# A change to a kernel

A Trainium2 kernel in raw Bass. Each change is traced through the code before it is run; then its result is given, and at the end why.

## The inputs

From the reference program:

~~~python
kernel_name = 'mk_lm_tower_d1_tok_ids768_r4_bd8a55'
~~~

The reference program's inputs, by name, type and shape:

~~~text
x: int32 [16, 128]
itok_BS_0_15: int32 [16, 128]
itok_BS_0_3: int32 [16, 128]
itok_BS_0_9999: int32 [16, 128]
itok_BS_0_2047: int32 [16, 128]
fside_BS_age_tau: float32 [16, 128]
fside_BS_delays_tau: float32 [16, 128]
L0_tok_word_table: float32 [8000, 192]
L0_tok_modalities_table: float32 [16, 192]
L0_tok_seg_table: float32 [4, 192]
L0_tok_npi_table: float32 [2500, 192]
L0_tok_posi_table: float32 [512, 192]
L0_tok_age_w: float32 [1, 191]
L0_tok_age_b: float32 [191]
L0_tok_age_w0: float32 [1, 1]
L0_tok_age_b0: float32 [1]
L0_tok_delay_w: float32 [1, 191]
L0_tok_delay_b: float32 [191]
L0_tok_delay_w0: float32 [1, 1]
L0_tok_delay_b0: float32 [1]
L0_tok_ln_gamma: float32 [192]
L0_tok_ln_beta: float32 [192]
L0_attn_qkv_w: float32 [576, 192]
L0_attn_qkv_b: float32 [576]
L0_attn_proj_w: float32 [192, 192]
L0_attn_proj_b: float32 [192]
L0_attn_q_norm_w: float32 [16]
L0_attn_k_norm_w: float32 [16]
L0_ffn_ln_w: float32 [192]
L0_ffn_w_router: float32 [192, 16]
L0_ffn_wi: float32 [16, 192, 768]
L0_ffn_wo: float32 [16, 768, 192]
~~~

## The kernel

This version passes the check below. Parts that the changes do not touch are left out, as marked.

~~~python
from contextlib import ExitStack
import concourse.bass as bass
from concourse import mybir
F32 = mybir.dt.float32
BF16 = mybir.dt.bfloat16
I32 = mybir.dt.int32
U32 = mybir.dt.uint32
ALU = mybir.AluOpType
ACT = mybir.ActivationFunctionType
AX = mybir.AxisListType.X
P = 128
NSEQ = 16
D = 192
HALF = D // 2
HEADS = 12
HD = D // HEADS
GROUPS = 3
CHUNKS = HEADS // GROUPS
HPAD = 32
NE = 16
# ... lines 21 to 24 left out
BT = P // 2
# ... lines 26 to 29 left out
WI_COLS = FF + WI2
WO_COLS = FC * D
WCOL = WI_COLS + WO_COLS
REST = (slice(D2, P), slice(0, D2))
REST_D = (slice(P, D), slice(0, D2))
GW = GROUPS * HPAD
MODAL_V, SEG_V, WORD_V, NPI_V, POS_V = 16, 4, 8000, 2500, 512
T2V = D - 1
NPAIR = NSEQ // 2
NBLK = NSEQ * P // BT + NE
NTILE = NBLK // 2
ROW = 2 * D + 1
BIG = float(1 << 20)
# ... lines 43 to 51 stand in the diff
WCOL_SPARE = 3072
ARENA_SPARE = 384
def tower_kernel(nc, t, out):
    assert NBLK == 48 and NTILE == 24
    ctx = ExitStack()
    with ctx:
        def sb(name, shape, dt=F32):
            return ctx.enter_context(nc.sbuf_tensor(name, shape, dt))
        sems = {}
        def sem(name):
            if name not in sems:
                sems[name] = ctx.enter_context(nc.semaphore("s_" + name))
            return sems[name]
        weights = sb("weights", [P, NE * WCOL])
        w_by_expert = weights[:, :].rearrange("p (e c) -> p e c", e=NE)
        shared = sb("shared", [P, SHARED])
        def carver(ap, start, end):
            at = [start]
            def carve(cols):
                a = at[0]
                at[0] += cols
                assert at[0] <= end, (at[0], end)
                return ap[:, a:a + cols]
            return carve
# ... lines 76 to 83 stand in the diff
        qk_pad = [arena(2 * HEADS * HPAD) for _ in range(2)]
        kT = [arena(CHUNKS * P) for _ in range(2)]
        qT = [arena(CHUNKS * P) for _ in range(2)]
        arena(WCOL_SPARE)
        v_aug = [arena(HEADS * HPAD) for _ in range(2)]
        h_all = arena(NSEQ * D)
# ... lines 90 to 96 stand in the diff
        share_a(4 * WCOL - 4992 - HEADS * HPAD)
        row = [share_a(ROW) for _ in range(2)]
        h1 = [share_a(D) for _ in range(2)]
        x2 = [share_a(D) for _ in range(2)]
        o_sb = [share_a(D) for _ in range(2)]
        hid = share_b(FF)
        hidT = share_b(FC * P)
        res = [share_b(D) for _ in range(2)]
        gT = share_b(2 * P)
        grow = [share_b(ROW) for _ in range(4)]
        ident = sb("ident", [P, P])
        identb = sb("identb", [P, 3, P], BF16)
# ... lines 109 to 118 stand in the diff
        wrapped = shared[:, 2 * D + 5 * NSEQ:2 * D + 10 * NSEQ].rearrange("p (k n) -> p k n", k=5)
        qk_norm = sb("qk_norm", [GW, 2])
        qk_scale = sb("qk_scale", [GW, 1])
        mhalf = sb("mhalf", [P, 2])
        expert_iota = sb("expert_iota", [P, NE])
        token_iota = sb("token_iota", [P, NSEQ])
        pair_small = sb("small", [P, 2, 160])
        small = [pair_small[:, u, :] for u in range(2)]
# ... lines 127 to 142 stand in the diff
        blk_col = sb("blk_col", [P, NTILE], I32)
        blk_entry = sb("blk_entry", [P, NTILE], I32)
        blk_token = sb("blk_token", [P, NTILE], I32)
        half_pos = sb("half_pos", [P, 1])
        low_half = sb("low_half", [P, 1])
        oidx = [sb(f"oidx{u}", [P, 1], I32) for u in range(2)]
        psum = [ctx.enter_context(nc.psum_tensor(f"psum{u}", [P, 4, 512], F32)) for u in range(2)]
        psum_s = [psum[u][:, 0:3, :] for u in range(2)]
        psum_m = [psum[u][:, 3, :] for u in range(2)]
        def cols(tile, start, n):
            return tile[:, start:start + n]
        def both(start):
            return pair_small[:, :, start]
        STATS, MV, RSTD1, MV2, RSTD2, MV3, RSTD3, SSQ, RSTDN = 0, 8, 10, 12, 14, 16, 18, 20, 22
        NMR1, NMR2, NMR3, STATS3, RSUM, TOP, NEGTOP, EXPS, ZSUM, ONEH, SCR = 24, 25, 26, 28, 72, 84, 92, 93, 109, 110, 126
        TOPF, PRIO, BASE, KEEP, DEST, SPLITNO = 144, 145, 146, 147, 148, 149
        pair_dram = nc.dram_tensor("pair_rows", [MODAL_V * SEG_V, D], F32).ap()
        rows = nc.dram_tensor("token_rows", [NSEQ * P, ROW], F32).ap()
        lists = nc.dram_tensor("expert_lists", [BT * NLISTS, 1], I32).ap()
        def freed(eng, semaphore, value):
            if not isinstance(value, int) or value > 0:
                eng.wait_ge(semaphore, value)
        def seqs(i):
            return [(u, 2 * i + u) for u in range(2)]
# ... lines 167 to 177 stand in the diff
        N_CONST = 6
        LG = 0
        block = ctx.enter_context(nc.Block())
        @block.sync
        def _(sp):
            def load(name, dst, src):
                sp.dma_start(dst, src).then_inc(sem(name), 16)
# ... lines 185 to 191 stand in the diff
            load("const", wqkv[0:HALF, 0, :], t["qkv_wT"][0:HALF, :])
            load("const", wqkv[0:HALF + 1, 1, :], t["qkv_wT"][HALF:D + 1, :])
            load("const", wproj[0:HALF, 0, :], t["proj_wT"][0:HALF, :])
            load("const", wproj[0:HALF + 1, 1, :], t["proj_wT"][HALF:D + 1, :])
            load("const", wrout[:, :, :], t["w_router"].rearrange("(k p) f -> p k f", p=HALF))
            load("const", qk_norm[:, :], t["qk_norm"])
            sp.wait_ge(sem("zeroed"), 1)
            load("lists0", lists.rearrange("(p q) o -> p (q o)", p=P), no_token)
            def load_expert(e):
                loaded = sem(f"weights{e}")
                for b in range(2):
                    f = slice(b * WI2, (b + 1) * WI2)
                    sp.dma_start(w_by_expert[:, e, f], t["wi"][e][b * D2:b * D2 + P, f]).then_inc(loaded, 16)
# ... lines 205 to 208 left out
            def load_expert_at(e):
                at = e * WCOL
                for b in range(2):
                    f = slice(b * WI2, (b + 1) * WI2)
                    sp.dma_start(weights[:, bass.ds(at + b * WI2, WI2)],
                                 t["wi"][bass.ds(e, 1), b * D2:b * D2 + P, f].rearrange("o p f -> p (o f)")).then_inc(sem("weights"), 16)
                    sp.dma_start(weights[REST[b], bass.ds(at + FF, WI2)],
                                 t["wi"][bass.ds(e, 1), REST_D[b], f].rearrange("o p f -> p (o f)")).then_inc(sem("weights"), 16)
                sp.dma_start(weights[:, bass.ds(at + WI_COLS, WO_COLS)].rearrange("p (k f) -> p k f", k=FC),
                             t["wo"][bass.ds(e, 1), :, :].rearrange("o (k p) f -> p (o k) f", p=P)).then_inc(sem("weights"), 16)
            def store_and_load(i, experts):
                for u, n in seqs(i):
                    sp.wait_ge(sem("out0"), n + 1)
                    sp.dma_start(out[bass.ds(n * P, P), :], x2[u]).then_inc(sem("out_plain"), 16)
                    sp.dma_start(rows[bass.ds(n * P, P), :], row[u]).then_inc(sem("out_plain"), 16)
                for e in experts:
                    load_expert_at(e)
            sp.wait_ge(sem("xn"), 2)
            for e in range(EARLY):
# ... lines 228 to 234 stand in the diff
            for e in range(ARENA_FIRST + 1, NE - 2):
                load_expert(e)
            sp.wait_ge(sem("p_logit"), NSEQ)
            load_expert(NE - 2)
            load_expert(NE - 1)
            sp.wait_ge(sem("out_plain"), 32 * (NSEQ - 2))
            sp.wait_ge(sem("rows_last"), 32)
            sp.wait_ge(sem("out_last"), 32)
            sp.wait_ge(sem("scattered0"), 16 * (NTILE // 2))
# ... lines 244 to 258 stand in the diff
            nc.gpsimd.affine_select(out=ident[:, :], in_=ident[:, :], compare_op=ALU.not_equal, fill=1.0,
                                    base=0, pattern=[[-1, P]], channel_multiplier=1).then_inc(sem("ident"), 1)
            nc.gpsimd.affine_select(out=identb[:, 2, :], in_=identb[:, 2, :], compare_op=ALU.is_equal, fill=0.0,
                                    base=0, pattern=[[-1, P]], channel_multiplier=1).then_inc(sem("ident"), 1)
            nc.gpsimd.affine_select(out=identb[:, 0, :], in_=identb[:, 0, :], compare_op=ALU.is_ge, fill=0.0,
                                    base=0, pattern=[[1, P]], channel_multiplier=-1).then_inc(sem("ident"), 1)
            nc.gpsimd.memset(mhalf[:, :], -0.5).then_inc(sem("g"), 1)
            nc.gpsimd.iota(expert_iota[:, :], [[1, NE]], base=0, channel_multiplier=0,
                           allow_small_or_imprecise_dtypes=True).then_inc(sem("ident"), 1)
            nc.gpsimd.iota(token_iota[:, :], [[P, NSEQ]], base=0, channel_multiplier=1,
                           allow_small_or_imprecise_dtypes=True).then_inc(sem("ident"), 1)
            nc.gpsimd.iota(list_edge[:, :], [[BT, SPLIT]], base=BT, channel_multiplier=0,
                           allow_small_or_imprecise_dtypes=True).then_inc(sem("ident"), 1)
# ... lines 272 to 321 stand in the diff
                ).then_inc(sem("listed"), 16)
            def turn_pair(i):
                if live(i):
                    power(i, (MV3 + 1, RSTD3), "var3", "rstd3")
                    power(i, (SSQ, RSTDN), "ssq_e", "rstdn")
                    for u, n in seqs(i):
# ... lines 328 to 342 stand in the diff
                    enlist(i, 0)
                    enlist(i, 1)
                if live(i + 3):
# ... lines 346 to 352 stand in the diff
                G.indirect_dma_start(
                    out=blk_token[:, q:q + 1], out_offset=None, in_=lists,
                    in_offset=bass.IndirectOffsetOnAxis(ap=blk_entry[:, q:q + 1], axis=0),
                ).then_inc(sem(f"blk_token{q % 4}"), 16)
            def gather_rows(q):
                pool.wait_ge(sem(f"blk_token{q % 4}"), 16 * (q // 4 + 1))
                G.indirect_dma_start(
                    out=grow[q % 4], out_offset=None, in_=rows,
                    in_offset=bass.IndirectOffsetOnAxis(ap=blk_token[:, q:q + 1], axis=0),
# ... lines 362 to 370 left out
            pool.wait_ge(sem("out_plain"), 32 * (NSEQ - 2))
# ... lines 372 to 383 left out
                scatter(q)
        @block.scalar
        def _(act):
# ... lines 387 to 402 stand in the diff
                    freed(act, sem("p_xT"), 2 * i)
                    normalize(xn[u], h_all[:, bass.ds((n + 1) * D - D, D)], u, RSTD2, NMR2).then_inc(sem("xn"), 1)
            def turn_x(i, u):
                act.wait_ge(sem("p_xT"), 2 * i + u + 1)
                S.copy(xT[u][0:HALF, :], psum_s[u][0:HALF, 2, 0:2 * P]).then_inc(sem("xT"), 1)
            def squared(i, u):
                act.wait_ge(sem("p_qkv"), 2 * i + u + 1)
                freed(act, sem("ssqk0"), 2 * i)
                S.activation(squares[u], psum_s[u][:, 0, 0:2 * D], ACT.Square).then_inc(sem("sq"), 1)
            def values(i, u):
                n = 2 * i + u
                act.wait_ge(sem("p_qkv"), n + 1)
                freed(act, sem("p_pv"), n - 1 if not isinstance(i, int) or i else 0)
                S.copy(v_aug[u].rearrange("p (h d) -> p h d", d=HPAD)[:, :, 0:HD],
                       psum_s[u][:, 1, 0:D].rearrange("p (h d) -> p h d", d=HD)).then_inc(sem("v"), 1)
            def copy_pv(i, u):
                act.wait_ge(sem("p_pv"), 2 * i + u + 1)
                S.copy(pvT[u], psum_m[u][:, 0:HEADS * HPAD]).then_inc(sem("pvT"), 1)
# ... lines 421 to 432 left out
            def exp_logits(i):
                for u, n in seqs(i):
                    act.wait_ge(sem("negtop"), i + 1)
                    act.wait_ge(sem("topi"), n + 1)
                    S.activation(cols(small[u], EXPS, NE), psum_m[u][:, LG:LG + NE], ACT.Exp,
                                 bias=cols(small[u], NEGTOP, 1), accum_out=cols(small[u], ZSUM, 1)).then_inc(sem("zsum"), 1)
            def exp_scores(i, u):
                act.wait_ge(sem("p_sT"), 2 * i + u + 1)
                S.activation(probsT[u], psum_s[u].rearrange("p b c -> p (b c)"), ACT.Exp).then_inc(sem("probs"), 1)
            def turn_o(i, u):
                act.wait_ge(sem("p_oT"), 2 * i + u + 1)
                S.copy(oT[u][0:HALF, :], psum_m[u][0:HALF, 2 * P:4 * P]).then_inc(sem("oT"), 1)
            def third_norm(i):
                for u, n in seqs(i):
                    act.wait_ge(sem("nmr3"), i + 1)
                    freed(act, sem("out_plain"), 64 * i)
                    normalize(x2[u], h1[u], u, RSTD3, NMR3).then_inc(sem("x2"), 1)
            def row_square(i):
                for u, n in seqs(i):
                    act.wait_ge(sem("x2"), n + 1)
                    S.activation(o_sb[u], x2[u], ACT.Square, accum_out=cols(small[u], SSQ + 1, 1)).then_inc(sem("ssq"), 1)
# ... lines 454 to 470 stand in the diff
                    copy_pv(i, 1)
                    turn_o(i, 0)
                    turn_o(i, 1)
                if live(i + 1):
                    values(i + 1, 1)
                    if isinstance(i, int) and i == -1:
                        act.wait_ge(sem("qk_scale"), 1)
                    turn_qk(i + 1, 0)
                    turn_qk(i + 1, 1)
                if live(i + 2):
                    attn_in(i + 2)
                if live(i):
                    third_norm(i)
                    row_square(i)
                if live(i + 1):
                    turn_guard(i + 1, 0)
                    if isinstance(i, int) and i == -1:
                        act.wait_ge(sem("lists0"), 16)
                    exp_scores(i + 1, 0)
                    turn_guard(i + 1, 1)
                if live(i):
                    turn_n(i, 0)
                    turn_n(i, 1)
                if live(i + 2):
                    turn_x(i + 2, 0)
                if live(i + 1):
# ... lines 497 to 503 stand in the diff
                act.wait_ge(sem("b_gT"), q + 1)
                S.copy(gT, psum[0][:, 2, 0:2 * P]).then_inc(sem("gT"), 1)
            def relu(q):
                act.wait_ge(sem("b_hid"), q + 1)
                S.activation(hid.rearrange("p (b c) -> p b c", b=2), hid_ps, ACT.Relu).then_inc(sem("hid"), 1)
            def turn_hid(q):
                act.wait_ge(sem("b_hidT"), q + 1)
                S.copy(hidT, hidT_ps).then_inc(sem("hidT"), 1)
            for u, n in seqs(NPAIR - 1):
                act.wait_ge(sem("base"), n + 1)
                act.wait_ge(sem("normed"), n + 1)
                act.wait_ge(sem("rp"), n + 1)
# ... lines 516 to 528 left out
                    relu(q + 1)
        @block.vector
        def _(dve):
# ... lines 532 to 537 stand in the diff
                V.memset(v_aug[u].rearrange("p (h d) -> p h d", d=HPAD)[:, :, HD:HD + 1], 1.0).then_inc(sem("ones"), 1)
# ... lines 539 to 544 stand in the diff
                V.tensor_scalar(wrapped[:, k, :], rawid[:, k, :], 0.0, float(rows), ALU.is_lt, ALU.mult).then_inc(sem("wrap"), 1)
            for k, rows in tables:
                dve.wait_ge(sem("wrap"), k + 1)
                V.tensor_tensor(wrapped[:, k, :], wrapped[:, k, :], rawid[:, k, :], ALU.add).then_inc(sem("wrap"), 1)
            for k, rows in tables:
                dve.wait_ge(sem("wrap"), len(tables) + k + 1)
                V.tensor_scalar(wrapped[:, k, :], wrapped[:, k, :], 0.0, float(rows - 1), ALU.max, ALU.min).then_inc(sem("wrap"), 1)
            dve.wait_ge(sem("wrap"), 3 * len(tables))
            V.tensor_copy(ids[:, :, 0:3], wrapped[:, 0:3, :].rearrange("p k n -> p n k")).then_inc(sem("ids"), 1)
            V.scalar_tensor_tensor(ids[:, :, 3], wrapped[:, 3, :], float(SEG_V), wrapped[:, 4, :], ALU.mult, ALU.add).then_inc(sem("ids"), 1)
            dve.wait_ge(sem("pair_parts"), 32)
            V.tensor_tensor(pair_table[:, 0:D], pair_table[:, 0:D], pair_table[:, D:2 * D], ALU.add).then_inc(sem("pair_sum"), 1)
            for u in range(2):
# ... lines 558 to 603 stand in the diff
                    dve.wait_ge(sem("stats" + tag), n + 1)
                    V.bn_aggr(cols(small[u], mv_at, 2), cols(small[u], stats_at, 6)).then_inc(sem("mv" + tag), 1)
                v = both(mv_at + 1)
                dve.wait_ge(sem("mv" + tag), 2 * i + 2)
                V.tensor_scalar(v, v, eps, None, ALU.add).then_inc(sem(made), 1)
            def shift(i, mv_at, rstd_at, nmr_at, tag):
                dve.wait_ge(sem("rstd" + tag), i + 1)
                V.scalar_tensor_tensor(both(nmr_at), both(mv_at), -1.0, both(rstd_at),
# ... lines 612 to 628 stand in the diff
                    V.tensor_reduce(ms_qk[:, u, :], squares[u].rearrange("p (h d) -> p h d", d=HD), AX, ALU.add).then_inc(sem("ssqk0"), 1)
                v, y, w = (x[:, :, :].rearrange("p u h -> p (u h)") for x in (ms_qk, rs_qk, nr_qk))
                dve.wait_ge(sem("ssqk0"), 2 * i + 2)
                V.tensor_scalar(v, v, 1.0 / HD, RMS_EPS, ALU.mult, ALU.add).then_inc(sem("ssqk"), 1)
                dve.wait_ge(sem("ssqk"), i + 1)
                V.tensor_scalar(y.bitcast(I32), v.bitcast(I32), -0.5, RSQRT_BITS, ALU.mult, ALU.add).then_inc(sem("guess"), 1)
                dve.wait_ge(sem("guess"), i + 1)
                for k in range(3):
                    V.scalar_tensor_tensor(w, y, -0.5, y, ALU.mult, ALU.mult).then_inc(sem("newton"), 1)
                    dve.wait_ge(sem("newton"), 9 * i + 3 * k + 1)
                    V.tensor_tensor(w, w, v, ALU.mult).then_inc(sem("newton"), 1)
                    dve.wait_ge(sem("newton"), 9 * i + 3 * k + 2)
                    V.scalar_tensor_tensor(y, w, 1.5, y, ALU.add, ALU.mult).then_inc(sem("newton"), 1)
                    dve.wait_ge(sem("newton"), 9 * i + 3 * k + 3)
                for u, n in seqs(i):
                    V.tensor_tensor(qk_pad[u].rearrange("p (h d) -> p h d", d=HPAD)[:, :, 0:HD],
                                    psum_s[u][:, 0, 0:2 * D].rearrange("p (h d) -> p h d", d=HD),
                                    rs_qk[:, u, :].unsqueeze(2).broadcast_to([P, 2 * HEADS, HD]), ALU.mult).then_inc(sem("qk"), 1)
# ... lines 647 to 664 left out
                    freed(dve, sem("base"), 2 * i)
# ... lines 666 to 696 left out
            def place(i):
# ... lines 698 to 700 left out
                    V.reciprocal(row[u][:, 2 * D:2 * D + 1], cols(s, ZSUM, 1)).then_inc(sem("rp"), 1)
# ... lines 702 to 724 left out
                V.scalar_tensor_tensor(both(DEST), both(SPLITNO), 1.0 - BT * NLISTS, both(DEST), ALU.mult, ALU.add).then_inc(sem("dest3"), 1)
                dve.wait_ge(sem("dest3"), i + 1)
                V.scalar_tensor_tensor(both(DEST), both(TOPF), float(SPLIT), both(DEST), ALU.mult, ALU.add).then_inc(sem("dest4"), 1)
                dve.wait_ge(sem("dest4"), i + 1)
                dve.wait_ge(sem("tokcol"), 2 * i + 2)
                V.tensor_scalar(slots[:, :], both(DEST), float(NLISTS), None, ALU.subtract).then_inc(sem("dest"), 1)
            def turn_pair(i):
                if live(i):
                    residual(i)
                    variance(i, lambda u, n: h1[u], "h1", "var3", STATS3, MV3, NORM_EPS, "3")
                if live(i + 2):
                    shift(i + 2, MV2, RSTD2, NMR2, "2")
                if live(i):
                    shift(i, MV3, RSTD3, NMR3, "3")
                if live(i + 1):
                    if isinstance(i, int) and i == -1:
                        dve.wait_ge(sem("zeros"), 4)
                    guard(i + 1, 0)
                    guard(i + 1, 1)
# ... lines 744 to 761 stand in the diff
                        dve.wait_ge(sem("const"), 16 * N_CONST)
                        V.scalar_tensor_tensor(qk_scale[:, :], qk_norm[:, 0:1], HD ** -0.5, qk_norm[:, 1:2], ALU.mult, ALU.mult).then_inc(sem("qk_scale"), 1)
                        dve.wait_ge(sem("zeros"), 2)
                    head_norm(i + 2)
                if live(i + 1):
# ... lines 767 to 776 stand in the diff
                ins.then_inc(sem("plan"), 1)
                dve.wait_ge(sem("plan"), steps[0])
            dve.wait_ge(sem("total"), NSEQ + 1)
            dve.wait_ge(sem("halves"), 3)
            big, big2 = (shared[:, 4608 + 512 * k:4608 + 512 * k + NTILE * NE].rearrange("p (j e) -> p j e", e=NE) for k in range(2))
            nb, cum, ones = (cols(plan, a, NE) for a in (16, 32, 48))
# ... lines 783 to 823 left out
            dve.wait_ge(sem("weights"), 80 * ARENA_FIRST)
# ... lines 825 to 845 left out
        def _(pe):
            T = nc.tensor
# ... lines 848 to 864 left out
            def turn_qk(i, u):
                n = 2 * i + u
                pe.wait_ge(sem("qk"), n + 1)
                for c in range(CHUNKS):
                    last = T.transpose(psum_s[u][0:GW, 2, c * P:(c + 1) * P], k_pad(u)[:, c * GW:(c + 1) * GW], ident[:, :])
                last.then_inc(sem("p_kT"), 1)
                pe.wait_ge(sem("v"), n + 1)
                for c in range(CHUNKS):
                    last = T.transpose(psum_s[u][0:GW, 1, c * P:(c + 1) * P], qk_pad[u][:, c * GW:(c + 1) * GW], ident[:, :])
                last.then_inc(sem("p_qT0"), 1)
            def guard_scores(i, u):
# ... lines 876 to 878 left out
                for h in range(HEADS):
                    c, g = divmod(h, GROUPS)
                    rows_ = slice(g * HPAD, g * HPAD + HD)
                    last = T.matmul(psum_s[u][:, g, c * P:(c + 1) * P], qT[u][rows_, c * P:(c + 1) * P],
# ... lines 883 to 895 left out
            def subtract_guard(i, u):
                pe.wait_ge(sem("guardT"), 2 * i + u + 1)
                for h in range(HEADS):
                    c, g = divmod(h, GROUPS)
                    at, rows_ = g * HPAD + c, slice(g * HPAD, g * HPAD + CHUNKS)
                    last = T.matmul(psum_s[u][:, g, c * P:(c + 1) * P], identb[rows_, 2, at:at + 1].broadcast_to([CHUNKS, P]),
                                    guardT[u][rows_, :], start=False, stop=c == CHUNKS - 1)
                last.then_inc(sem("p_sT"), 1)
            def attend(i, u):
                pe.wait_ge(sem("probs"), 2 * i + u + 1)
                freed(pe, sem("total"), 2 * i + 1 if not isinstance(i, int) or i else 0)
                for h in range(HEADS):
                    c, g = divmod(h, P // HPAD)
                    at = (h % GROUPS * CHUNKS + h // GROUPS) * P
                    last = T.matmul(psum_m[u][g * HPAD:(g + 1) * HPAD, c * P:(c + 1) * P], v_aug[u][:, h * HPAD:(h + 1) * HPAD],
                                    probsT[u][:, at:at + P], start=True, stop=True)
                last.then_inc(sem("p_pv"), 1)
            def turn_pv(i, u):
                pe.wait_ge(sem("pvT"), 2 * i + u + 1)
                for c in range(HEADS * HPAD // P):
                    last = T.transpose(psum_m[u][:, c * P:(c + 1) * P], pvT[u][:, c * P:(c + 1) * P], ident[:, :])
# ... lines 917 to 939 left out
            def turn_pair(i):
                if live(i):
                    attend(i, 0)
                    attend(i, 1)
                    turn_pv(i, 0)
                    turn_pv(i, 1)
                if live(i + 1):
                    turn_qk(i + 1, 0)
                if live(i):
                    turn_o(i, 0)
                    turn_o(i, 1)
                    project(i, 0)
                    project(i, 1)
                if live(i + 1):
                    turn_qk(i + 1, 1)
                    guard_scores(i + 1, 0)
                    guard_scores(i + 1, 1)
                    turn_guard(i + 1, 0)
                    scores_T(i + 1, 0)
                    subtract_guard(i + 1, 0)
                    turn_guard(i + 1, 1)
                    scores_T(i + 1, 1)
                if live(i):
                    turn_n(i, 0)
                    turn_n(i, 1)
                if live(i + 2):
                    turn_x(i + 2, 0)
                if live(i + 1):
                    subtract_guard(i + 1, 1)
                if live(i):
                    logits(i, 0)
                    logits(i, 1)
                if live(i + 2):
                    qkv(i + 2, 0)
                    turn_x(i + 2, 1)
                if live(i):
                    places(i, 0)
# ... lines 977 to 983 stand in the diff
            hid_ps = psum[0][:, 0:2, 0:WI2]
            hidT_ps = psum[1][:, 0:2, :].rearrange("p b c -> p (b c)")[:, 0:FC * P]
            def turn_rows(q):
                pe.wait_ge(sem(f"rows{q % 4}"), 16 * (q // 4 + 1))
                g, to = grow[q % 4], psum[0][:, 2, :]
                T.transpose(to[:, 0:P], g[:, 0:P], ident[:, :])
                T.transpose(to[:, P:2 * P], g[:, D2:D], ident[:, :]).then_inc(sem("b_gT"), 1)
            def hidden(q):
# ... lines 992 to 997 left out
                for b in range(2):
                    for k in range(2):
                        at = (1 - b) * P + k * BT
                        last = T.matmul(hid_ps[k * BT:(k + 1) * BT, b, :], gT[REST[b], at:at + BT],
                                        w_now[q % 2][k][REST[b], FF:WI_COLS], start=False, stop=True)
                last.then_inc(sem("b_hid"), 1)
            def turn_hid(q):
                pe.wait_ge(sem("hid"), q + 1)
                for c in range(FC):
                    last = T.transpose(hidT_ps[:, c * P:(c + 1) * P], hid[:, c * P:(c + 1) * P], ident[:, :])
                last.then_inc(sem("b_hidT"), 1)
            def output(q):
# ... lines 1010 to 1012 left out
                for c in range(FC):
                    for k in range(2):
                        last = T.matmul(psum[q % 2][k * BT:(k + 1) * BT, 3, 0:D], hidT[:, c * P + k * BT:c * P + (k + 1) * BT],
                                        w_now[q % 2][k][:, WI_COLS + c * D:WI_COLS + (c + 1) * D], start=c == 0, stop=c == FC - 1)
                last.then_inc(sem("b_y"), 1)
# ... lines 1018 to 1026 left out
def kernel(**inputs):
    import numpy as np
    import concourse.bacc as bacc
    from concourse.bass_utils import run_bass_kernel_spmd
    a = {k: np.asarray(v) for k, v in inputs.items()}
    tok = "L0_tok_"
    ids = [a["x"], a["itok_BS_0_9999"], a["itok_BS_0_2047"], a["itok_BS_0_15"], a["itok_BS_0_3"]]
# ... lines 1034 to 1050 stand in the diff
        "w_router": a["L0_ffn_w_router"],
        "wi": a["L0_ffn_wi"],
        "wo": a["L0_ffn_wo"],
    }
    arrays = {"in_" + k: np.ascontiguousarray(v) for k, v in arrays.items()}
# ... lines 1056 to 1062 left out
~~~

## The check

Each version is built for the chip and then run in the instruction-level simulator with its race detector on. The run must end, and the outputs must be finite and agree with the reference within bounds. A version can fail by a data race, a semaphore race, a deadlock, NaN or inf, wrong values, a read of memory that it has not written, or a refusal by the build. The simulator fills memory that was never written with NaN and refuses most reads of bytes that still belong to an earlier tile.

## Change 1, to the kernel above

~~~diff
--- before.py
+++ after.py
@@ -43,9 +43,8 @@
 RSQRT_BITS = 1597463007.0
 ROUND = 12582912.0
 TWO_PI = 6.283185307179586
-TWO_PI_HI = 6.28125
-TWO_PI_LO = TWO_PI - TWO_PI_HI
-PI_BELOW = 3.1415925
+TWO_PI_BELOW = 6.283185
+WAVE = 4
 LN_EPS, NORM_EPS, RMS_EPS = 1e-12, 1e-5, 1e-6
 SHARED = 13188
 ARENA_FIRST = 9
@@ -76,8 +75,6 @@
         arena = carver(weights, ARENA_FIRST * WCOL + ARENA_SPARE, NE * WCOL)
         share_a = carver(shared, 0, SHARED)
         share_b = carver(shared, 0, SHARED)
-        terms = [arena(6 * D) for _ in range(2)]
-        turns = [arena(2 * D) for _ in range(2)]
         xn = [arena(D) for _ in range(2)]
         xT = [arena(2 * P) for _ in range(2)]
         squares = [arena(2 * D) for _ in range(2)]
@@ -90,7 +87,9 @@
         oT = [arena(2 * P) for _ in range(2)]
         pvT = [share_a(HEADS * HPAD) for _ in range(2)]
         nT = oT
-        probsT = [share_a(HEADS * P) for _ in range(2)]
+        probs_pair = share_a(2 * HEADS * P)
+        probsT = [probs_pair[:, u * HEADS * P:(u + 1) * HEADS * P] for u in range(2)]
+        waves = [x.rearrange("p (n f) -> p n f", n=WAVE) for x in probsT]
         wqkv = share_a(2 * 3 * D)[0:HALF + 1, :].rearrange("p (k f) -> p k f", k=2)
         wproj = share_a(2 * D)[0:HALF + 1, :].rearrange("p (k f) -> p k f", k=2)
         w_now = [[share_b(WCOL) for _ in range(2)] for _ in range(2)]
@@ -109,10 +108,10 @@
         guard16 = [sb(f"guard16{u}", [P, GW], BF16) for u in range(2)]
         guardT = [sb(f"guardT{u}", [GW, P], BF16) for u in range(2)]
         wrout = sb("wrout", [HALF, 2, NE])
-        vectors = sb("vectors", [P, 7, D])
-        t2v_w, t2v_b = vectors[:, 0:2, :], vectors[:, 2:4, :]
-        gamma_bc, beta_bc, lnw_bc = (vectors[:, k, :] for k in (4, 5, 6))
-        tau = sb("tau", [P, 2, NSEQ])
+        vectors = sb("vectors", [P, 3, D])
+        gamma_bc, beta_bc, lnw_bc = (vectors[:, k, :] for k in range(3))
+        tau_rows = arena(NSEQ * P)[0:4, :]
+        time_w = sb("time_w", [4, 2 * D + 1])
         ids = sb("ids", [P, NSEQ, 4], I32)
         pair_table = shared[0:MODAL_V * SEG_V, 0:2 * D]
         rawid = shared[:, 2 * D:2 * D + 5 * NSEQ].bitcast(I32).rearrange("p (k n) -> p k n", k=5)
@@ -127,16 +126,16 @@
         ms_qk = sb("ms_qk", [P, 2, 2 * HEADS])
         rs_qk = sb("rs_qk", [P, 2, 2 * HEADS])
         nr_qk = sb("nr_qk", [P, 2, 2 * HEADS])
-        idx4 = [sb(f"idx4{u}", [P, 4], I32) for u in range(2)]
         slots = sb("slot_i", [P, 2], I32)
         slot_i = [slots[:, u:u + 1] for u in range(2)]
         tops = sb("top_i", [P, 2, 8], U32)
         top_i = [tops[:, u, :] for u in range(2)]
         onehot16 = [sb(f"onehot16{u}", [P, NE], BF16) for u in range(2)]
         total = sb("total", [P, NE])
-        no_token = shared[:, 1152:1152 + P].bitcast(I32)
+        no_token = shared[:, 560:560 + P].bitcast(I32)
         tok_col = [sb(f"tok_col{u}", [P, 1], I32) for u in range(2)]
         list_edge = sb("list_edge", [P, SPLIT])
+        round_up = sb("round_up", [P, 1])
         plan = shared[:, 5888:6288]
         blk_idx = sb("blk_idx", [P, NTILE])
         blk_pen = sb("blk_pen", [P, NTILE])
@@ -167,11 +166,7 @@
         def live(i):
             return not isinstance(i, int) or 0 <= i < NPAIR
         def phase_a(eng, ahead, turn):
-            for i in range(-ahead, 1):
-                turn(i)
-            with eng.Fori(1, NPAIR - ahead) as i:
-                turn(i)
-            for i in range(NPAIR - ahead, NPAIR):
+            for i in range(-ahead, NPAIR):
                 turn(i)
         EARLY = 3
         assert ARENA_FIRST - EARLY == NPAIR - 2
@@ -185,7 +180,8 @@
             load("raw_ids", rawid[:, :, :], t["ids"].rearrange("k p n -> p k n"))
             load("pair_parts", pair_table[:, 0:D], t["modal_table"].unsqueeze(1).broadcast_to([MODAL_V, SEG_V, D]))
             load("pair_parts", pair_table[:, D:2 * D], t["seg_table"].unsqueeze(0).broadcast_to([MODAL_V, SEG_V, D]))
-            load("vectors", tau[:, :, :], t["taus"].rearrange("k p n -> p k n"))
+            load("time", tau_rows[2:4, :], t["taus"])
+            load("time", time_w[:, :], t["time_w"])
             load("vectors", vectors[:, :, :], t["vectors"].partition_broadcast(P))
             sp.wait_ge(sem("pair_sum"), 1)
             load("pair_stored", pair_dram, pair_table[:, 0:D])
@@ -228,7 +224,6 @@
                 load_expert_at(e)
             with sp.Fori(0, ARENA_FIRST - EARLY) as i:
                 store_and_load(i, [i + EARLY])
-            sp.wait_ge(sem("summed"), NSEQ)
             load_expert(ARENA_FIRST)
             store_and_load(NPAIR - 2, [])
             sp.wait_ge(sem("p_sT"), NSEQ)
@@ -244,15 +239,6 @@
             sp.wait_ge(sem("scattered1"), 16 * (NTILE // 2))
         @block.gpsimd
         def _(pool):
-            turn = {name: pool.alloc_register("turn_" + name) for name in ("idx4", "rp", "dest")}
-            for name, first in (("idx4", 11), ("rp", 3), ("dest", 2)):
-                pool.reg_mov(turn[name], first)
-            def arrived(name, value):
-                if isinstance(value, int):
-                    pool.wait_ge(sem(name), value)
-                else:
-                    pool.wait_ge(sem(name), turn[name])
-                    pool.reg_add(turn[name], turn[name], 1)
             nc.gpsimd.memset(ident[:, :], 0.0).then_inc(sem("g"), 1)
             nc.gpsimd.memset(identb[:, :, :], 1.0).then_inc(sem("g"), 1)
             pool.wait_ge(sem("g"), 2)
@@ -272,50 +258,38 @@
             nc.gpsimd.iota(blk_idx[:, :], [[2, NTILE]], base=0, channel_multiplier=0,
                            allow_small_or_imprecise_dtypes=True).then_inc(sem("ident"), 1)
             G = nc.gpsimd
-            def gather_tables(i, u, part):
-                n = 2 * i + u
-                if part == 0:
-                    freed(pool, sem("summed"), 2 * i)
-                    G.tensor_copy(idx4[u][:, :], ids[:, bass.ds(n, 1), :].rearrange("p a k -> p (a k)")).then_inc(sem("idx4"), 1)
-                    arrived("idx4", n + 1)
+            def gather_tables(i, parts):
                 tables = (t["word_table"], t["npi_table"], t["posi_table"], pair_dram)
-                for k in (2 * part, 2 * part + 1):
-                    if k == 3 and isinstance(i, int) and n == 0:
-                        pool.wait_ge(sem("pair_stored"), 16)
-                    G.indirect_dma_start(
-                        out=terms[u][:, k * D:(k + 1) * D], out_offset=None, in_=tables[k],
-                        in_offset=bass.IndirectOffsetOnAxis(ap=idx4[u][:, k:k + 1], axis=0),
-                    ).then_inc(sem(f"gathered{u}"), 16)
+                for k in parts:
+                    for u, n in seqs(i):
+                        if k == 0:
+                            pool.wait_ge(sem("timed"), n // WAVE + 1)
+                        else:
+                            pool.wait_ge(sem(f"gathered{u}"), 64 * i + 16 * k)
+                        if k == 3 and n == 0:
+                            pool.wait_ge(sem("pair_stored"), 16)
+                        G.indirect_dma_start(
+                            out=h_all[:, n * D:(n + 1) * D], out_offset=None, in_=tables[k],
+                            in_offset=bass.IndirectOffsetOnAxis(ap=ids[:, n, k:k + 1], axis=0),
+                            compute_op=ALU.add,
+                        ).then_inc(sem(f"gathered{u}"), 16)
             def power(i, src, made, done):
                 pool.wait_ge(sem(made), i + 1)
                 G.tensor_tensor(both(src[1]), both(src[0]), mhalf[:, :], ALU.pow).then_inc(sem(done), 1)
             def embed(i):
                 power(i, (MV + 1, RSTD1), "var1", "rstd1")
-            def scale_shift(i):
-                if isinstance(i, int) and i == 0:
-                    pool.wait_ge(sem("vectors"), 32)
-                for u, n in seqs(i):
-                    h = h_all[:, bass.ds(n * D, D)]
-                    pool.wait_ge(sem("ident"), 7)
-                    pool.wait_ge(sem("ln1a"), n + 1)
-                    G.tensor_tensor(h, h, gamma_bc, ALU.mult).then_inc(sem("ln1b"), 1)
-                for u, n in seqs(i):
-                    h = h_all[:, bass.ds(n * D, D)]
-                    pool.wait_ge(sem("ident"), 7)
-                    pool.wait_ge(sem("ln1b"), n + 1)
-                    G.tensor_tensor(h, h, beta_bc, ALU.add).then_inc(sem("h"), 1)
             def unrouted(i, u):
                 n = 2 * i + u
-                pool.wait_ge(sem("base"), n + 1 if isinstance(i, int) else turn["rp"])
-                arrived("rp", n + 1)
+                pool.wait_ge(sem("base"), n + 1)
+                pool.wait_ge(sem("rp"), n + 1)
                 G.tensor_scalar(x2[u], row[u][:, 0:D], row[u][:, 2 * D:2 * D + 1], None, ALU.mult).then_inc(sem("rp_n"), 1)
                 pool.wait_ge(sem("rp_n"), n + 1)
                 G.tensor_tensor(x2[u], x2[u], row[u][:, D:2 * D], ALU.add).then_inc(sem("out0"), 1)
             def enlist(i, u):
                 if u == 0:
-                    if isinstance(i, int) and i == 0:
+                    if i == 0:
                         pool.wait_ge(sem("lists0"), 16)
-                    arrived("dest", i + 1)
+                    pool.wait_ge(sem("dest"), i + 1)
                 G.indirect_dma_start(
                     out=lists, out_offset=bass.IndirectOffsetOnAxis(ap=slot_i[u], axis=0),
                     in_=tok_col[u][:, :], in_offset=None, bounds_check=BT * NLISTS - 1, oob_is_err=False,
@@ -328,15 +302,11 @@
                         pool.wait_ge(sem("x2"), n + 1)
                         G.tensor_tensor(row[u][:, D:2 * D], x2[u], h1[u], ALU.add).then_inc(sem("base"), 1)
                 if live(i + 4):
-                    gather_tables(i + 4, 0, 0)
+                    gather_tables(i + 4, (0, 1))
                 if live(i + 3):
                     embed(i + 3)
                 if live(i + 4):
-                    gather_tables(i + 4, 1, 0)
-                    gather_tables(i + 4, 0, 1)
-                    gather_tables(i + 4, 1, 1)
-                if live(i + 3):
-                    scale_shift(i + 3)
+                    gather_tables(i + 4, (2, 3))
                 if live(i):
                     unrouted(i, 0)
                     unrouted(i, 1)
@@ -346,7 +316,8 @@
                     power(i + 3, (MV2 + 1, RSTD2), "var2", "rstd2")
             pool.wait_ge(sem("g"), 3)
             pool.wait_ge(sem("ids"), 2)
-            phase_a(pool, 4, turn_pair)
+            for i in range(-4, NPAIR):
+                turn_pair(i)
             pool.wait_ge(sem("listed"), 16 * NSEQ)
             def list_tile(q):
                 pool.wait_ge(sem("blk_entry"), 1)
@@ -387,16 +358,13 @@
             S = nc.scalar
             def normalize(dst, src, u, rstd, nmr):
                 return S.activation(dst, src, ACT.Identity, scale=cols(small[u], rstd, 1), bias=cols(small[u], nmr, 1))
-            def sines(i, u):
-                r = turns[u].rearrange("p (k d) -> p k d", k=2)
-                a = terms[u][:, 4 * D:6 * D].rearrange("p (k d) -> p k d", k=2)
-                act.wait_ge(sem("reduced"), 2 * i + u + 1)
-                S.activation(a[:, :, 0:T2V], r[:, :, 0:T2V], ACT.Sin).then_inc(sem("sin"), 1)
-            def ln1(i):
-                for u, n in seqs(i):
-                    h = h_all[:, bass.ds(n * D, D)]
-                    act.wait_ge(sem("nmr1"), i + 1)
-                    normalize(h, h, u, RSTD1, NMR1).then_inc(sem("ln1a"), 1)
+            def sines(w):
+                act.wait_ge(sem("p_time"), w + 1)
+                freed(act, sem("timed"), w - 1)
+                S.activation(waves[w % 2], psum[w % 2][:, :, 0:2 * D], ACT.Identity, bias=round_up[:, 0:1]).then_inc(sem("rounded"), 1)
+            def sines_on(w):
+                act.wait_ge(sem("fraction"), w + 1)
+                S.activation(waves[w % 2], waves[w % 2], ACT.Sin, scale=TWO_PI_BELOW).then_inc(sem("sin"), 1)
             def attn_in(i):
                 for u, n in seqs(i):
                     act.wait_ge(sem("nmr2"), i + 1)
@@ -454,17 +422,9 @@
             def turn_pair(i):
                 if live(i + 1):
                     turn_x(i + 1, 1)
-                if live(i + 3):
-                    sines(i + 3, 0)
                 if live(i + 1):
                     squared(i + 1, 0)
-                if live(i + 3):
-                    sines(i + 3, 1)
-                if live(i + 1):
                     squared(i + 1, 1)
-                if live(i + 2):
-                    ln1(i + 2)
-                if live(i + 1):
                     values(i + 1, 0)
                 if live(i):
                     copy_pv(i, 0)
@@ -497,7 +457,13 @@
                     exp_scores(i + 1, 1)
                 if live(i):
                     exp_logits(i)
-            phase_a(act, 3, turn_pair)
+            act.wait_ge(sem("round_up"), 1)
+            for w in range(NSEQ // WAVE):
+                sines(w)
+                if w:
+                    sines_on(w - 1)
+            sines_on(NSEQ // WAVE - 1)
+            phase_a(act, 2, turn_pair)
             hid_ps = psum[0][:, 0:2, 0:WI2]
             hidT_ps = psum[1][:, 0:2, :].rearrange("p b c -> p (b c)")[:, 0:FC * P]
             def turn_rows(q):
@@ -532,6 +498,8 @@
             V = nc.vector
             logit_turn = dve.alloc_register("turn_logit")
             dve.reg_mov(logit_turn, 3)
+            V.memset(round_up[:, :], ROUND).then_inc(sem("round_up"), 1)
+            V.memset(tau_rows[0:2, :], 1.0).then_inc(sem("tau_ones"), 1)
             for u in range(2):
                 for tile in (xT[u], oT[u]):
                     V.memset(tile[HALF:HALF + 1, :], 1.0).then_inc(sem("ones"), 1)
@@ -539,6 +507,8 @@
                 V.memset(v_aug[u].rearrange("p (h d) -> p h d", d=HPAD)[:, :, HD + 1:HPAD], 0.0).then_inc(sem("ones"), 1)
             V.memset(no_token, 0).then_inc(sem("zeroed"), 1)
             V.memset(total[:, :], 0.0).then_inc(sem("total"), 1)
+            dve.wait_ge(sem("time"), 32)
+            V.tensor_scalar(time_w[:, 0:2 * D], time_w[:, 0:2 * D], 1.0 / TWO_PI, None, ALU.mult).then_inc(sem("time_w"), 1)
             dve.wait_ge(sem("raw_ids"), 16)
             tables = list(enumerate((WORD_V, NPI_V, POS_V, MODAL_V, SEG_V)))
             for k, rows in tables:
@@ -558,46 +528,28 @@
                 V.memset(qk_pad[u], 0.0).then_inc(sem("zeros"), 1)
             for u in range(2):
                 V.memset(guard16[u][:, :], 0.0).then_inc(sem("zeros"), 1)
-            dve.wait_ge(sem("vectors"), 32)
+            dve.wait_ge(sem("vectors"), 16)
             dve.wait_ge(sem("ident"), 7)
             V.tensor_scalar(low_half[:, :], token_iota[:, 0:1], float(BT), None, ALU.is_ge).then_inc(sem("halves"), 1)
             dve.wait_ge(sem("halves"), 1)
             V.scalar_tensor_tensor(half_pos[:, :], low_half[:, :], -float(BT), token_iota[:, 0:1], ALU.mult, ALU.add).then_inc(sem("halves"), 1)
             V.tensor_scalar(blk_idx[:, :], blk_idx[:, :], low_half[:, 0:1], None, ALU.add).then_inc(sem("halves"), 1)
-            def reduce_args(i):
-                a = [terms[u][:, 4 * D:6 * D].rearrange("p (k d) -> p k d", k=2) for u in range(2)]
-                for u, n in seqs(i):
-                    freed(dve, sem("summed"), 2 * i)
-                    for k in range(2):
-                        V.scalar_tensor_tensor(a[u][:, k, :], t2v_w[:, k, :], tau[:, k, bass.ds(n, 1)], t2v_b[:, k, :],
-                                               ALU.mult, ALU.add).then_inc(sem("arg"), 1)
-                r = [turns[u].rearrange("p (k d) -> p k d", k=2) for u in range(2)]
-                for u, n in seqs(i):
-                    dve.wait_ge(sem("arg"), 2 * n + 2)
-                    freed(dve, sem("sin"), 2 * i)
-                    V.tensor_scalar(r[u], a[u], 1.0 / TWO_PI, ROUND, ALU.mult, ALU.add).then_inc(sem("turn0"), 1)
-                for u, n in seqs(i):
-                    dve.wait_ge(sem("turn0"), n + 1)
-                    V.tensor_scalar(r[u], r[u], ROUND, None, ALU.subtract).then_inc(sem("turn1"), 1)
-            def reduce_args_on(i):
-                a = [terms[u][:, 4 * D:6 * D].rearrange("p (k d) -> p k d", k=2) for u in range(2)]
-                r = [turns[u].rearrange("p (k d) -> p k d", k=2) for u in range(2)]
-                for u, n in seqs(i):
-                    x = a[u][:, :, 0:T2V]
-                    dve.wait_ge(sem("turn1"), n + 1)
-                    V.scalar_tensor_tensor(x, r[u][:, :, 0:T2V], -TWO_PI_HI, x, ALU.mult, ALU.add).then_inc(sem("turn2"), 1)
-                for u, n in seqs(i):
-                    x, y = a[u][:, :, 0:T2V], r[u][:, :, 0:T2V]
-                    dve.wait_ge(sem("turn2"), n + 1)
-                    V.scalar_tensor_tensor(y, y, -TWO_PI_LO, x, ALU.mult, ALU.add).then_inc(sem("turn3"), 1)
-                for u, n in seqs(i):
-                    y = r[u][:, :, 0:T2V]
-                    dve.wait_ge(sem("turn3"), n + 1)
-                    V.tensor_scalar(y, y, PI_BELOW, -PI_BELOW, ALU.min, ALU.max).then_inc(sem("reduced"), 1)
+            def fraction(w):
+                dve.wait_ge(sem("rounded"), w + 1)
+                t0 = psum[w % 2][:, :, 0:2 * D]
+                V.scalar_tensor_tensor(waves[w % 2], waves[w % 2], ROUND, t0, ALU.subtract, ALU.subtract, reverse1=True).then_inc(sem("fraction"), 1)
+            def add_times(w):
+                h = h_all[:, w * WAVE * D:(w + 1) * WAVE * D].rearrange("p (n d) -> p n d", n=WAVE)
+                dve.wait_ge(sem("fraction"), w + 1)
+                V.tensor_copy(h[:, :, T2V:D], psum[w % 2][:, :, 2 * D:2 * D + 1]).then_inc(sem("linear"), 1)
+                dve.wait_ge(sem("sin"), w + 1)
+                x = waves[w % 2]
+                V.tensor_tensor(h[:, :, 0:T2V], x[:, :, 0:T2V], x[:, :, D:D + T2V], ALU.add).then_inc(sem("timed"), 1)
             def variance(i, src, source, made, stats_at, mv_at, eps, tag):
                 for u, n in seqs(i):
                     dve.wait_ge(sem("ident"), 7)
-                    dve.wait_ge(sem(source), n + 1)
+                    if source:
+                        dve.wait_ge(sem(source), n + 1)
                     V.bn_stats(cols(small[u], stats_at, 6), src(u, n)).then_inc(sem("stats" + tag), 1)
                 for u, n in seqs(i):
                     dve.wait_ge(sem("ident"), 7)
@@ -612,17 +564,20 @@
                                        ALU.mult, ALU.mult).then_inc(sem("nmr" + tag), 1)
             def h_of(u, n):
                 return h_all[:, bass.ds(n * D, D)]
-            def sum_terms(i):
-                for u, n in seqs(i):
-                    dve.wait_ge(sem("sin"), n + 1)
+            def embed_stats(i):
+                for u, n in seqs(i):
                     dve.wait_ge(sem(f"gathered{u}"), 64 * (i + 1))
-                    V.tensor_tensor(terms[u][:, 0:3 * D], terms[u][:, 0:3 * D], terms[u][:, 3 * D:6 * D], ALU.add).then_inc(sem("added0"), 1)
-                for u, n in seqs(i):
-                    dve.wait_ge(sem("added0"), n + 1)
-                    V.tensor_tensor(terms[u][:, 0:D], terms[u][:, 0:D], terms[u][:, D:2 * D], ALU.add).then_inc(sem("added1"), 1)
-                for u, n in seqs(i):
-                    dve.wait_ge(sem("added1"), n + 1)
-                    V.tensor_tensor(h_of(u, n), terms[u][:, 0:D], terms[u][:, 2 * D:3 * D], ALU.add).then_inc(sem("summed"), 1)
+                variance(i, h_of, None, "var1", STATS, MV, LN_EPS, "1")
+                for u, n in seqs(i):
+                    h = h_of(u, n)
+                    dve.wait_ge(sem("mv1"), 2 * i + u + 1)
+                    V.scalar_tensor_tensor(h, h, cols(small[u], MV, 1), gamma_bc, ALU.subtract, ALU.mult).then_inc(sem("centred"), 1)
+            def embed_done(i):
+                for u, n in seqs(i):
+                    h = h_of(u, n)
+                    dve.wait_ge(sem("rstd1"), i + 1)
+                    dve.wait_ge(sem("centred"), n + 1)
+                    V.scalar_tensor_tensor(h, h, cols(small[u], RSTD1, 1), beta_bc, ALU.mult, ALU.add).then_inc(sem("h"), 1)
             def head_norm(i):
                 for u, n in seqs(i):
                     dve.wait_ge(sem("sq"), n + 1)
@@ -744,18 +699,10 @@
                 if live(i):
                     experts_eps(i)
                 if live(i + 3):
-                    variance(i + 3, h_of, "summed", "var1", STATS, MV, LN_EPS, "1")
+                    embed_stats(i + 3)
                 if live(i):
                     experts_in(i)
-                if live(i + 4):
-                    reduce_args(i + 4)
-                if live(i):
                     choose(i)
-                if live(i + 3):
-                    shift(i + 3, MV, RSTD1, NMR1, "1")
-                if live(i + 4):
-                    reduce_args_on(i + 4)
-                if live(i):
                     place(i)
                 if live(i + 2):
                     if isinstance(i, int) and i == -2:
@@ -767,10 +714,14 @@
                     attended(i + 1, 0)
                     attended(i + 1, 1)
                 if live(i + 3):
+                    embed_done(i + 3)
                     variance(i + 3, h_of, "h", "var2", STATS, MV2, NORM_EPS, "2")
-                if live(i + 4):
-                    sum_terms(i + 4)
-            phase_a(dve, 4, turn_pair)
+            for w in range(NSEQ // WAVE):
+                fraction(w)
+                if w:
+                    add_times(w - 1)
+            add_times(NSEQ // WAVE - 1)
+            phase_a(dve, 3, turn_pair)
             steps = [0]
             def planned(ins):
                 steps[0] += 1
@@ -977,7 +928,16 @@
                     places(i, 1)
                 if live(i + 2):
                     qkv(i + 2, 1)
+            pe.wait_ge(sem("time_w"), 1)
+            pe.wait_ge(sem("tau_ones"), 1)
+            for w in range(NSEQ // WAVE):
+                freed(pe, sem("linear"), w - 1)
+                for k in range(WAVE):
+                    n = w * WAVE + k
+                    last = T.matmul(psum[w % 2][:, k, 0:2 * D + 1], tau_rows[0:4, n * P:(n + 1) * P], time_w[0:4, :], start=True, stop=True)
+                last.then_inc(sem("p_time"), 1)
             pe.wait_ge(sem("ident"), 7)
+            pe.wait_ge(sem("linear"), NSEQ // WAVE)
             pe.wait_ge(sem("ones"), 8)
             pe.wait_ge(sem("const"), 16 * N_CONST)
             phase_a(pe, 2, turn_pair)
@@ -1034,17 +994,24 @@
     qk_norm = np.zeros((GROUPS, HPAD, 2), a["L0_attn_q_norm_w"].dtype)
     qk_norm[:, :HD, 0] = a["L0_attn_q_norm_w"]
     qk_norm[:, :HD, 1] = a["L0_attn_k_norm_w"]
+    time_w = np.zeros((4, 2 * D + 1), a[tok + "age_w"].dtype)
+    for k, name in enumerate(("age", "delay")):
+        time_w[k, k * D:k * D + T2V] = a[tok + name + "_b"]
+        time_w[k, 2 * D:] = a[tok + name + "_b0"]
+        time_w[2 + k, k * D:k * D + T2V] = a[tok + name + "_w"][0]
+        time_w[2 + k, 2 * D:] = a[tok + name + "_w0"][0]
     arrays = {
         "ids": np.stack([x.T for x in ids]),
-        "taus": np.stack([a["fside_BS_age_tau"].T, a["fside_BS_delays_tau"].T]),
+        "taus": np.stack([a["fside_BS_age_tau"].reshape(-1), a["fside_BS_delays_tau"].reshape(-1)]),
+        "time_w": time_w,
         "word_table": a[tok + "word_table"],
         "npi_table": a[tok + "npi_table"],
         "posi_table": a[tok + "posi_table"],
         "modal_table": a[tok + "modalities_table"],
         "seg_table": a[tok + "seg_table"],
         "vectors": np.concatenate([a[tok + x].reshape(-1) for x in (
-            "age_w", "age_w0", "delay_w", "delay_w0", "age_b", "age_b0", "delay_b", "delay_b0", "ln_gamma", "ln_beta",
-        )] + [a["L0_ffn_ln_w"]]).reshape(7, D),
+            "ln_gamma", "ln_beta",
+        )] + [a["L0_ffn_ln_w"]]).reshape(3, D),
         "qkv_wT": np.concatenate([a["L0_attn_qkv_w"].T, a["L0_attn_qkv_b"][None]]),
         "proj_wT": np.concatenate([a["L0_attn_proj_w"].T, a["L0_attn_proj_b"][None]]),
         "qk_norm": qk_norm.reshape(GW, 2),
~~~

### Trace

1. The hunks, in order:
   - Constants: `TWO_PI_HI`, `TWO_PI_LO` and `PI_BELOW` go; `TWO_PI_BELOW` and `WAVE = 4` arrive.
   - Arena: `terms` (2 x 1152 columns) and `turns` (2 x 384) leave the front.
   - `probsT` becomes halves of `probs_pair`, aliased by `waves`.
   - `vectors` shrinks to 3 rows; `tau_rows` (arena, 2048 columns) and `time_w` are new.
   - `idx4` goes, `round_up` arrives, `no_token` moves to 560.
   - `phase_a` is fully unrolled.
   - sync: loads on `time`; the wait `sem("summed"), NSEQ` goes.
   - gpsimd: registers go; gathers accumulate straight into `h_all`; `scale_shift` goes.
   - scalar: `sines`, `sines_on`; `ln1` goes.
   - vector: `fraction`, `add_times`, `embed_stats`, `embed_done`.
   - tensor: time matmuls into both PSUM tensors. Host: `time_w`, `taus`.

2. Time arithmetic. `tau_rows[0:2]` is memset to 1.0 and rows 2:4 hold the taus; `time_w` rows 0 and 1 hold biases, rows 2 and 3 weights, so K=4 gives w*tau+b for both halves. Columns 0:384 are scaled by 1/2π and column 384 is not. ACT adds ROUND with one rounding. The vector op forms waves-ROUND, then, with `reverse1`, t0 minus that: a fraction in [-0.5, 0.5]. Times 6.283185 it stays inside ±π. It has one PSUM operand (t0) and one SBUF operand, which the Trainium skill's PSUM page allows. Output width 385 fits a 512-column bank. Values close.

3. Wave handshake, by hand.
   - w=0,1: PE writes psum[0], psum[1] freely, after `time_w` and `tau_ones`.
   - w=2: PE waits `linear`>=1, from add_times(0), which follows fraction(0). ACT's read of psum[0] finished at `rounded`=1, which fraction(0) awaited.
   - ACT sines(2) waits `p_time`>=3 and `timed`>=1. `timed` needs `sin`>=1, from sines_on(0), which ACT issues before sines(2). No cycle.
   - w=3: `linear`>=2 comes from add_times(1), after fraction(2), which needs `rounded`=3 from sines(2). It closes.
   - Phase A's PE work waits `linear`>=4, past all reads of PSUM. `probsT` reuse: the first exp_scores follows all the sines in ACT's order and needs `h`, which hangs on `timed`. Closed.

4. Accumulating gathers, destination hazard. For u, k=1 waits `64 * i + 16`, k=2 waits 64i+32, k=3 waits 64i+48. Each equals everything issued on `gathered{u}` so far, so each accumulate is complete before the next on the same bytes. The first accumulate waits `timed`, n//4+1. No lost add.

5. Same semaphore, the other waiter: `dve.wait_ge(sem(f"gathered{u}"), 64 * (i + 1))` in `embed_stats`. Can anything beyond pair i's own four gathers count toward it?
   - Pool turn -4: gathers k=0,1, then k=2,3, of pair 0. The last waits 48 and issues k=3. Issued on gathered0: 64.
   - Still turn -4: `live(i)` and `live(i+3)` are false, so no `var1` or `var2` wait follows.
   - Turn -3: `live(1)` opens gather_tables(1, (0, 1)). For k=0, u=0, n=2, the only wait is `timed` >= 2//4+1 = 1, long satisfied. It issues a further +16 on gathered0.
   - The old `freed(pool, sem("summed"), 2 * i)` held pair i's gathers until pair i-1 had been consumed. It is gone.
   - DVE's wait for 64 can therefore be outstanding while k=3 of pair 0 and k=0 of pair 1 are both in flight. Total possible is 80; 64 can be made of 48 + part of k=3 + part of k=0 of pair 1.

   The Trainium skill's DMA page describes this: two in-flight DMAs sharing one semaphore let a wait pass before the earlier has landed, because each engine posts its own +1. One gpsimd queue does not order completions across 16 engines. The k=1 wait on 80 comes after the k=0 issue, so it does not help.

6. A middle pair. For pair 4, k=2,3 are issued in turn 0 after embed(3), which waits `var1` of pair 3. Pair 5's k=0 in turn 1 follows unrouted(0), enlist(0), the var2 power for pair 3 and turn 1's head (var3, x2 of pair 1). None depends on gathered for pair 4, so the shared wait recurs. For pair 7 nothing follows it, so its wait of 512 is exact. The suspicion stands for pairs 0 to 6.

7. Removed wait `sem("summed"), NSEQ` before `load_expert(ARENA_FIRST)`. What lies in slot 9 now? WCOL: `big` sits at 4608, share_b must fit 13188 and the arena must fit seven slots, giving FF=768 and WCOL=2304 (FF below 720 would not hold the arena). Slot 9 is columns 20736 to 23040. The arena starts at 20736+384=21120.
   - Before: `terms` filled 21120 to 23424, so slot 9 held only terms.
   - After: xn 21120 to 21504, xT to 22016, squares to 22784, qk_pad from 22784.

   The printed wi loads write slot columns 0 to 768, that is 20736 to 21504, over both xn tiles.

8. Is that load ordered after the last use of xn? It issues after store_and_load(5), which waits `out0`>=12. That follows `rp` of pair 5, hence exp_logits(5), hence PE logits(5). In PE's turn 5 the order is turn_x(7,0), logits(5), qkv(7,0), turn_x(7,1). The read of xn[1] in turn_x(7,1) follows logits(5), but the SP chain covers it: before the 12th `rp` DVE waits `p_prio` >= 11, which comes from places(5,0), behind turn_x(7,1). But xT (to 22016) lies in slot 9 too, and nothing in the SP chain waits for ACT's write of xT[1] in turn_x(7,1) or for PE's read of it in qkv(7,1): the load of slot 9 can run against them, a data race.

9. Further shift. `WCOL_SPARE` stays 3072, so qk_pad ends at 24320, kT 25344, qT 26368, spare 29440, v_aug 30208. Slot 12 (27648 to 29952) now holds part of v_aug, and load_expert(12) waits only for `p_sT`=16, while attend(7) reads v_aug after the last probabilities. A second data race, late in phase A.

10. Rest. `no_token` at 560:688 lies above wrapped's end at 544, so it is disjoint from the ids work. `vectors` now has one load and DVE waits 16. `embed_done` waits `rstd1` and `centred` before rewriting h; `variance` with source None follows the gathered waits in DVE order. `gamma_bc` is covered by the `vectors` wait. The arena total falls by 1024 columns, so the carver assert holds.

11. Ranking. Steps 8 and 9 are data races, met at the end of phase A, around pairs 5 to 7. Step 5 is met at the first pair: a DMA wait whose count the next pair's gather can supply, regardless of timing of later work. The passing code keeps separate names (`rows_last`, `out_last`, `blk_token{q % 4}`) where later DMA increments could otherwise mix into a count, so such mixing matters here. The forecast is a semaphore race on `gathered0` or `gathered1`, with a data race on slot 9 as the next candidate.

Verdict before the run: it fails with a semaphore race (chance of passing: 4 in 100).

### Result

The version failed with a semaphore race.

~~~text
SemaphoreRace: DVE (I-1808) waits for semaphore $130 s_gathered0 >= 64, which can be met by Pool (I-244) (incremented it to 16), Pool (I-252) (incremented it to 32), Pool (I-260) (incremented it to 48), Pool (I-269) (incremented it to 64) and also by Pool (I-244) (incremented it to 16), Pool (I-252) (incremented it to 32), Pool (I-260) (incremented it to 48), Pool (I-269) (incremented it to 64), Pool (I-277) (incremented it to 80), Pool (I-285) (incremented it to 96): on hardware the wait may pass after either.
~~~

## Trying a fix

Step 5 found it: `s_gathered0 >= 64` counts I-244 to I-269, while I-277 and I-285 are pair 1's k=0 and k=1. Pool must await `64 * i` before k=0. The data races on slot 9 (xT) and slot 12 (v_aug) hold too, so the old arena offsets return, `tau_rows` first.

~~~diff
--- before.py
+++ after.py
@@ -76,4 +76,6 @@
         share_a = carver(shared, 0, SHARED)
         share_b = carver(shared, 0, SHARED)
+        tau_rows = arena(NSEQ * P)[0:4, :]
+        arena(8 * P)
         xn = [arena(D) for _ in range(2)]
         xT = [arena(2 * P) for _ in range(2)]
@@ -111,5 +113,4 @@
         vectors = sb("vectors", [P, 3, D])
         gamma_bc, beta_bc, lnw_bc = (vectors[:, k, :] for k in range(3))
-        tau_rows = arena(NSEQ * P)[0:4, :]
         time_w = sb("time_w", [4, 2 * D + 1])
         ids = sb("ids", [P, NSEQ, 4], I32)
@@ -265,6 +266,5 @@
                         if k == 0:
                             pool.wait_ge(sem("timed"), n // WAVE + 1)
-                        else:
-                            pool.wait_ge(sem(f"gathered{u}"), 64 * i + 16 * k)
+                        freed(pool, sem(f"gathered{u}"), 64 * i + 16 * k)
                         if k == 3 and n == 0:
                             pool.wait_ge(sem("pair_stored"), 16)
~~~

Every gather on one name now follows the completion of all earlier ones, so no later increment can replace a counted one, and Pool waits only on its own DMAs. `tau_rows` and the gap take 3072 columns, so xn starts at 24192 again and v_aug at 32512; expert loads touch them only after `p_sT` or `p_logit`. The arena is exactly full. Left-out lines or another hidden fault in the new time path remain the risk. Chance of passing: 80 in 100.

The patched version passed the check.

The pass confirms that the race on `s_gathered0` is gone; the patched version was not run on a chip. The patch cures the fault. It gives up the overlap of a pair's k=0 gather with the previous pair's k=3 on the same `u`. "Pool waits only on its own DMAs" fits only the added wait: k=0 still waits for `timed`. The arena hunk, which rests on the derived WCOL = 2304, was not tested alone.

## Why change 1 failed

The message and the Trainium skill's DMA page decide it: each engine posts its own +1, so a wait for part of the total of DMAs in flight together can be met by a mix of their increments before the earlier DMA has landed. Where a wait counts the increments of DMAs in flight, an increment that it did not count is safe only when ordered after the wait or after the increments it counted. Before the change, `freed(pool, sem("summed"), 2 * i)` gave that order. A chip would be harmed: `bn_stats` could read rows of `h_all` before the last addition landed.

The trace in hindsight. Step 5 decided it, by the true cause. Its 80 is the most that can have been issued while pair 0's k=3 is still in flight. The message goes on to 96 because k=1 of pair 1 follows once 80 is reached, and Pool needs no `var1` before it.

Steps 7 to 9 name a second fault that the results do not settle, since no run tested it separately. WCOL = 2304 was derived rather than printed. By that figure the patched version lacks the fault: slot 9 holds only columns of `tau_rows`, whose readers finish before phase A; `xn` starts in slot 10, loaded after `p_sT`, and `v_aug` lies in slot 14, loaded after `p_logit`.

To carry over. When a change drops the wait that kept the next round of DMAs behind the consumer, recount each shared DMA semaphore: check whether the next round's increments are ordered after the consumer's wait or after the increments that this wait counts. If they are ordered after neither, the wait can pass early.
